# A change to a kernel

A Trainium2 kernel in raw Bass. Each change is traced through the code before it is run; then its result is given, and at the end why.

## The inputs

From the reference program:

~~~python
kernel_name = 'mk_lm_tower_d1_tok_ids1024_r4_9ceb83'
~~~

The reference program's inputs, by name, type and shape:

~~~text
x: int32 [8, 512]
L0_tok_W: float32 [50257, 256]
L0_tok_lora_A: float32 [8, 50257]
L0_tok_lora_B: float32 [256, 8]
L0_attn_W_Q: float32 [16, 256, 1]
L0_attn_W_K: float32 [16, 256, 1]
L0_attn_W_V: float32 [16, 256, 64]
L0_attn_W_O: float32 [256, 64, 16]
L0_ffn_W: float32 [256, 256]
L0_ffn_b: float32 [256]
L0_ffn_lora_down: float32 [4, 100]
L0_ffn_lora_up: float32 [50, 4]
L0_ffn_down_aux: float32 [100, 256]
L0_ffn_up_aux: float32 [256, 50]
~~~

## The kernel

This version passes the check below. Parts that the changes do not touch are left out, as marked.

~~~python
from contextlib import ExitStack
import concourse.bass as bass
from concourse import mybir
F32 = mybir.dt.float32
F32R = mybir.dt.float32r
I32 = mybir.dt.int32
ALU = mybir.AluOpType
ACT = mybir.ActivationFunctionType
P = 128
BATCHES = 8
C = 4
T = C * P
D = 256
KD = D // P
H = 16
E = 64
HE = H * E
PAIRS = HE // P
G = 4
HG = H // G
FEAT = 2
R = 8
COPIES = 4
QKV = HE + 2 * H
THIRD = QKV // 3
VLAST = HE - 2 * THIRD
ROW = D + R
LN_EPS = 1e-5
DEN_EPS = 1e-6
LORA_SCALE = 16.0 / 8.0
QUARTER_PI = 3.141592653589793 / 4
FACTORS = 4
N_THIRDS = 3 * C
C_CAUSAL, C_ONES, C_IDENT = 0, P, 2 * P
C_LO_K, C_LO_Q, C_HEAD, C_HALFPI = 3 * P, 3 * P + 1, 3 * P + 2, 3 * P + 2 + HG
C_EPS, C_POWER, C_TILE = C_HALFPI + 1, C_HALFPI + 2, C_HALFPI + 3
N_CONST = C_TILE + C
STEPS = [0, 4, 9, 12, 16, 20, 24, 28, 32]
AHEAD = [(0, 3), (1, 1), (1, 2), (1, 3), (2, 1), (2, 2), (2, 3), (3, 1), (3, 3)]
class Batch:
    def __init__(self, fixed, reg=None):
        self.fixed, self.reg = fixed, reg
        self.parity = fixed % 2
    def __add__(self, n):
        return Batch(self.fixed + n, self.reg)
    def times(self, n, k=0):
        v = self.fixed * n + k
        return v if self.reg is None else self.reg * (2 * n) + v
def third(b, n):
    if b.reg is None and b.fixed == 0:
        return (n, 2) if n < C else ((n - C) // 2, (n - C) % 2)
    return n // 3, n % 3
def done(b, per, k):
    return b.times(per, k)
def done_parity(b, per, k):
    v = (b.fixed // 2) * per + k
    return v if b.reg is None else b.reg * per + v
def tower(nc, idx, table, wqkv, wo, wff, ld_t, lu_t, da, ua_t, lb_t, bias, consts, out):
    with ExitStack() as ctx:
        def sb(name, shape, dt=F32):
            return ctx.enter_context(nc.sbuf_tensor(name, shape, dt))
        def sem(name):
            return ctx.enter_context(nc.semaphore(name))
        cst = sb("cst", [P, N_CONST])
        causal, ones, ident = (cst[:, o:o + P] for o in (C_CAUSAL, C_ONES, C_IDENT))
# ... lines 66 to 69 left out
        wqkv_hi, wqkv_lo = (sb(f"wqkv_{n}", [P, KD, QKV], F32R) for n in ("hi", "lo"))
        wo_hi, wo_lo = (sb(f"wo_{n}", [P, PAIRS, D], F32R) for n in ("hi", "lo"))
        wff_hi, wff_lo = (sb(f"wff_{n}", [P, KD, D], F32R) for n in ("hi", "lo"))
        lb_tiles = sb("lb_tiles", [P, C, D], F32R)
        bias_sb = sb("bias_sb", [P, D])
# ... lines 75 to 78 left out
        h2 = sb("h2", [P, C, D])
        y1, y2 = sb("y1", [P, C, D]), sb("y2", [P, C, D])
        y1_hi, y1_lo = (sb(f"y1_{n}", [P, KD, T], F32R) for n in ("hi", "lo"))
        y2_hi, y2_lo = (sb(f"y2_{n}", [P, KD, T], F32R) for n in ("hi", "lo"))
# ... lines 83 to 86 left out
        V = sb("V", [P, C, HE])
# ... lines 88 to 102 left out
        at_hi, at_lo = (sb(f"at_{n}", [P, PAIRS, C, P], F32R) for n in ("hi", "lo"))
        outb = sb("outb", [P, 2, C, D])
# ... lines 105 to 110 left out
        ps = ctx.enter_context(nc.psum_tensor("ps", [P, 8, 512], F32))
        heads_ps = ps[:, 0:2, :].rearrange("p a (b t) -> p (a b) t", t=P)
        proj_ps = [ps[:, 4 - i, :].rearrange("p (c n) -> p c n", n=D) for i in range(2)]
        def third_ps(n):
            return ps[:, 3 + (1 + n) % 2, 0:THIRD]
# ... lines 116 to 118 left out
        misc = ps[:, 7, :]
        misc_pair = misc.rearrange("p (c n) -> p c n", n=D)
# ... lines 121 to 137 left out
        s_yhi = [sem(f"y{i}_hi_ready") for i in (1, 2)]
# ... lines 139 to 150 left out
        s_keep = sem("h1_kept")
        s_omm, s_h2, s_h2b, s_ffmm, s_out = (
            sem(n) for n in ("proj_mm", "h2_ready", "h2_bias_added", "ffn_mm", "out_ready"))
        s_stored = [sem(f"stored{i}") for i in range(2)]
        def iterations(eng, run):
            run(Batch(0), True, False)
            with eng.Fori(0, (BATCHES - 2) // 2) as i:
                run(Batch(1, i), False, False)
                run(Batch(2, i), False, False)
            run(Batch(BATCHES - 1), False, True)
        def added(b, pairs):
            return done(b, 2, pairs + 2)
        block = ctx.enter_context(nc.Block())
        @block.sync
        def _(sp):
            for i in range(2):
                sp.sem_inc(s_stored[i], 16)
            sp.dma_start(idx_sb[:, :], idx).then_inc(s_idx, 16)
            for dst, src in ((raw_ld, ld_t), (raw_da, da), (raw_lu, lu_t), (raw_ua, ua_t)):
                sp.dma_start(dst[0:src.shape[0], 0:src.shape[1]], src).then_inc(s_factors, 16)
            sp.dma_start(raw_lb, lb_t).then_inc(s_lb, 16)
            sp.dma_start(raw_ff, wff.rearrange("(k p) n -> p k n", p=P)).then_inc(s_ff, 16)
            sp.dma_start(bias_sb[:, :], bias.partition_broadcast(P)).then_inc(s_bias, 16)
            sp.wait_ge(s_gather[0], 16 * C)
            sp.dma_start(raw_wo, wo.rearrange("(k p) n -> p k n", p=P)).then_inc(s_wo, 16)
            def store(b):
                sp.wait_ge(s_out, added(b, 2))
                rows = out[bass.ds(b.times(T), T), :].rearrange("(c p) n -> p c n", p=P)
                sp.dma_start(rows, outb[:, b.parity, :, :]).then_inc(s_stored[b.parity], 16)
            def run(b, first, last):
                if not first:
                    store(b + -1)
            iterations(sp, run)
            e = Batch(BATCHES - 1)
            for pair in range(2):
                sp.wait_ge(s_out, added(e, pair + 1))
                first_row = e.fixed * T + 2 * pair * P
                rows = out[first_row:first_row + 2 * P, :].rearrange("(c p) n -> p c n", p=P)
                sp.dma_start(rows, outb[:, e.parity, 2 * pair:2 * pair + 2, :]).then_inc(s_stored[e.parity], 16)
            for i in range(2):
                sp.wait_ge(s_stored[i], 16 * (BATCHES // 2 + 1 + i))
        @block.gpsimd
        def _(pool):
            def gather(b, fresh=False):
                if not fresh:
                    pool.wait_ge(s_h1, done(b + -2, 2, 2))
                nc.gpsimd.tensor_copy(idx_cur[:, b.parity, :], idx_sb[:, bass.ds(b.times(C), C)]).then_inc(s_idxc, 1)
                pool.wait_ge(s_idxc, done(b, 1, 1))
                nc.gpsimd.tensor_tensor(idx_seen[:, :], idx_cur[:, b.parity, :], idx_cur[:, b.parity, :], ALU.add)
                for c in range(C):
                    pool.indirect_dma_start(
                        out=emb[:, b.parity, c, :], out_offset=None, in_=table,
                        in_offset=bass.IndirectOffsetOnAxis(ap=idx_cur[:, b.parity, c:c + 1], axis=0),
                    ).then_inc(s_gather[b.parity], 16)
            def add_bias(b, pair):
                pool.wait_ge(s_h2, done(b, 2, pair + 1))
                if pair == 0:
                    pool.wait_ge(s_stored[b.parity], done_parity(b, 16, 16))
                c = slice(2 * pair, 2 * pair + 2)
                nc.gpsimd.tensor_tensor(outb[:, b.parity, c, :], h2[:, c, :],
                                        bias_sb[:, :].unsqueeze(1).to_broadcast([P, 2, D]),
                                        ALU.add).then_inc(s_h2b, 1)
            def norm_rstd(which, b, pair):
                pool.wait_ge(s_mv[which], done(b, 2, pair + 1))
                c = slice(2 * pair, 2 * pair + 2)
                cols = [cst[:, i:i + 1].to_broadcast([P, 2]) for i in (C_EPS, C_POWER)]
                nc.gpsimd.tensor_tensor(ln_ve[which][:, c], ln_mv[which][:, c, 1], cols[0],
                                        ALU.add).then_inc(s_ve[which], 1)
                pool.wait_ge(s_ve[which], done(b, 2, pair + 1))
                nc.gpsimd.tensor_tensor(ln_rstd[which][:, c], ln_ve[which][:, c], cols[1],
                                        ALU.pow).then_inc(s_rstd[which], 1)
# ... lines 222 to 232 left out
            def run(b):
                fixed = b.reg is None
                if not (fixed and b.fixed == BATCHES - 1):
                    norm_rstd(0, b + 1, 0)
                    norm_rstd(0, b + 1, 1)
                if not (fixed and b.fixed >= BATCHES - 2):
                    gather(b + 2)
                if not (fixed and b.fixed == 0):
                    norm_rstd(1, b + -1, 0)
                    norm_rstd(1, b + -1, 1)
                    add_bias(b + -1, 0)
                    add_bias(b + -1, 1)
# ... lines 245 to 249 left out
            for n in range(BATCHES - 2, BATCHES):
                run(Batch(n))
            e = Batch(BATCHES - 1)
            for pair in range(2):
                norm_rstd(1, e, pair)
                add_bias(e, pair)
        @block.tensor
        def _(pe):
            def mm(*args, **kw):
                return nc.tensor.matmul(*args, skip_group_check=True, **kw)
            def split_mm(dst, lhs, rhs, slabs):
                n = 0
                for k in range(slabs):
                    for x, w in ((0, 0), (1, 0), (0, 1)):
                        last = mm(dst, lhs(x, k), rhs(w, k), start=(n == 0), stop=(n == 3 * slabs - 1))
                        n += 1
                return last
            def low_rank():
                pe.wait_ge(s_factors, 16 * FACTORS)
                mm(misc[0:4, 0:D], raw_ld[0:100, 0:4], raw_da[0:100, :], start=True, stop=True).then_inc(s_low, 1)
                pe.wait_ge(s_lowc, 1)
                mm(misc[0:50, 0:D], raw_lu[0:4, 0:50], low1[0:4, :], start=True, stop=True).then_inc(s_low, 1)
                pe.wait_ge(s_lowc, 2)
                for k in range(KD):
                    last = mm(misc_pair[:, k, :], low2[0:50, k * P:(k + 1) * P], raw_ua[0:50, :],
                              start=(k == 0), stop=True)
                last.then_inc(s_low, 1)
            def turn(dst, src):
                for c in range(C):
                    last = nc.tensor.transpose(dst[:, c * P:(c + 1) * P], src(c), ident)
                return last
            def turn_a(b):
                pe.wait_ge(s_arep, done(b, 1, 1))
                nc.tensor.transpose(misc[:, 0:P], a_rep[:, :], ident).then_inc(s_atp, 1)
            def lora(b, pair):
                pe.wait_ge(s_ast, done(b, 1, 1))
                for i in range(2):
                    last = mm(misc_pair[:, i, :], a_stack[:, :], lb_tiles[:, 2 * pair + i, :], start=(i == 0),
                              stop=True)
                last.then_inc(s_lora, 1)
            def turn_y(which, y, b, pair):
                pe.wait_ge(s_y[which], done(b, 2, pair + 1))
                for i in range(2):
                    for k in range(KD):
                        j = k * 2 + i
                        last = nc.tensor.transpose(misc[:, j * P:(j + 1) * P], y[:, 2 * pair + i, k * P:(k + 1) * P],
                                                   ident)
                last.then_inc(s_ytp[which], 1)
            def qkv(b, n):
                parts, w = (y1_hi, y1_lo), (wqkv_hi, wqkv_lo)
                c, j = third(b, n)
                if n == 0 or (c, third(b, n - 1)[0]) == (2, 1):
                    pe.wait_ge(s_ylo[0], done(b, 2, c // 2 + 1))
                if n >= 2:
                    pe.wait_ge(s_vev, done(b, N_THIRDS, n - 1))
                elif b.reg is None and b.fixed == 1:
                    pe.wait_ge(s_vev, done(b + -1, N_THIRDS, N_THIRDS - 1 + n))
                elif b.reg is not None or b.fixed > 0:
                    pe.wait_ge(s_h2, done(b + -2, 2, n + 1))
                split_mm(third_ps(n), lambda x, k: parts[x][:, k, c * P:(c + 1) * P],
                         lambda x, k: w[x][:, k, j * THIRD:(j + 1) * THIRD], KD).then_inc(s_vmm, 1)
            def out_proj(b, first_slab, end_slab):
                if b.reg is None and b.fixed == 0 and first_slab == 0:
                    pe.wait_ge(s_wdone, 3)
                parts, w = (at_hi, at_lo), (wo_hi, wo_lo)
                for slab in range(first_slab, end_slab):
                    c, k = slab // PAIRS, slab % PAIRS
                    dst = proj_ps[c // 2][:, c % 2, :]
                    if k % (PAIRS // 2) == 0 or slab == first_slab:
                        pe.wait_ge(s_atlo, done(b, 2 * C, slab // (PAIRS // 2) + 1))
                    if c % 2 == 0 and k == 0:
                        if b.reg is not None or b.fixed < BATCHES - 1:
                            pe.wait_ge(s_vev, done(b + 1, N_THIRDS, N_THIRDS - 1 + c // 2))
                        else:
                            pe.wait_ge(s_h2, done(b + -1, 2, c // 2 + 1))
                    for x, v in ((0, 0), (1, 0), (0, 1)):
                        last = mm(dst, parts[x][:, k, c, :], w[v][:, k, :], start=(k == 0 and x + v == 0),
                                  stop=(k == PAIRS - 1 and v == 1))
                    if c % 2 == 1 and k == PAIRS - 1:
                        last.then_inc(s_omm, 1)
            def k_sums(b):
                pe.wait_ge(s_fk, done(b, 1, 1))
                mm(sums_ps, causal, fk[:, :, :].rearrange("p c n -> p (c n)"), start=True, stop=False)
                n = H * FEAT
                for c in range(C - 1):
                    later = C - 1 - c
                    last = mm(sums_ps[:, (c + 1) * n:C * n].rearrange("p (c n) -> p c n", n=n), ones,
                              fk[:, c, :].unsqueeze(1).to_broadcast([P, later, n]), start=False, stop=(c == C - 2))
                last.then_inc(s_cumk, 1)
            def turn_k(b):
                pe.wait_ge(s_krep, done(b, 1, 1))
                turn(kt_ps, lambda c: k_rep[:, c, :]).then_inc(s_ktp, 1)
            def turn_q(b):
                pe.wait_ge(s_qrep, done(b, 1, 1))
                turn(qt_ps, lambda c: q_rep[:, c, :]).then_inc(s_qtp, 1)
            def weights(b, c, g):
                n = c * G + g
                if n == 0:
                    pe.wait_ge(s_kgrp, done(b, 1, 1))
                    pe.wait_ge(s_qhead, done(b, 1, 1))
                if n >= 2:
                    pe.wait_ge(s_wts, done(b, C * G, n - 1))
                mm(ps[:, 5 + n % 2, :].rearrange("p (h t) -> p h t", t=P), k_group[:, g, c * P:(c + 1) * P],
                   q_head[:, :, c * P:(c + 1) * P], start=True, stop=True).then_inc(s_wmm, 1)
            def cross(b, c, half):
                if c > 0:
                    pe.wait_ge(s_atlo, done(b, 2 * C, 2 * c - 1 + half))
                    if half == 0:
                        pe.wait_ge(s_st, done(b, C - 1, c))
                    if (c, half) == (1, 0):
                        pe.wait_ge(s_qgrp, done(b, 1, 1))
                    for i in range(2):
                        mm(heads_ps[:, 4 * half + i:4 * half + 4:2, :], st[:, i * P:(i + 1) * P],
                           q_group[:, 2 * half:2 * half + 2, c * P:(c + 1) * P], start=(i == 0), stop=False)
                elif b.reg is not None or b.fixed > 0:
                    pe.wait_ge(s_atlo, done(b + -1, 2 * C, 2 * C - 1 + half))
            def state(b, c):
                if c > 0:
                    pe.wait_ge(s_stm, done(b, C - 1, c))
                for g in range(G):
                    last = mm(state_ps[32 * g:32 * (g + 1), :], k_rep[:, c, 32 * g:32 * (g + 1)],
                              V[:, c, g * HG * E:(g + 1) * HG * E], start=(c == 0), stop=True,
                              tile_position=(0, 32 * g))
                last.then_inc(s_stmm, 1)
            def attend(b, c, g):
                pe.wait_ge(s_wts, done(b, C * G, c * G + g + 1))
                if b.reg is None and b.fixed == 0 and g == 0:
                    pe.wait_ge(s_vev, C + 2 * (c + 1))
                for h in range(g * HG, (g + 1) * HG):
                    half = slice(64 * (h % 2), 64 * (h % 2) + 64)
                    opens = c == 0 and h % 8 < 2
                    last = mm(heads_ps[half, h // 2, :], V[:, c, h * E:(h + 1) * E], wts[:, c % 2, h, :],
                              start=opens, stop=(h % 8 >= 6))
                last.then_inc(s_at, 1)
            def ffn(b, pair):
                parts, w = (y2_hi, y2_lo), (wff_hi, wff_lo)
                pe.wait_ge(s_ylo[1], done(b, 2, pair + 1))
                for i in range(2):
                    t = (2 * pair + i) * P
                    last = split_mm(misc_pair[:, i, :], lambda x, k: parts[x][:, k, t:t + P],
                                    lambda x, k: w[x][:, k, :], KD)
                last.then_inc(s_ffmm, 1)
            misc_read = []
            def with_misc(step, *args, until):
                if misc_read:
                    pe.wait_ge(*misc_read.pop())
                step(*args)
                misc_read.append(until)
            def do_turn_a(b):
                with_misc(turn_a, b, until=(s_ast, done(b, 1, 1)))
            def do_lora(b, pair):
                with_misc(lora, b, pair, until=(s_h1, done(b, 2, pair + 1)))
            def do_turn_y(which, y, b, pair):
                with_misc(turn_y, which, y, b, pair, until=(s_ylo[which], done(b, 2, pair + 1)))
            def do_ffn(b, pair):
                with_misc(ffn, b, pair, until=(s_out, added(b, pair + 1)))
            with_misc(low_rank, until=(s_wff, 1))
# ... lines 407 to 418 left out
            def between(b, c, g, first, last):
                prev, nxt = b + -1, b + 1
                if not last and (c, g) == (0, 1):
                    do_turn_y(0, y1, nxt, 0)
                if not last and (c, g) == (1, 2):
                    do_turn_y(0, y1, nxt, 1)
                if not first:
                    if (c, g) == (2, 2):
                        do_turn_y(1, y2, prev, 0)
# ... lines 428 to 430 left out
                        do_ffn(prev, 0)
                if not last and (c, g) in AHEAD:
                    qkv(nxt, AHEAD.index((c, g)))
                if last and c > 0 and g % 2 == 1:
                    half = 2 * (c - 1) + g // 2
                    out_proj(b, half * PAIRS // 2, (half + 1) * PAIRS // 2)
                if not first and (c, g) == (3, 3):
                    do_ffn(prev, 1)
            def run(b, first, last):
                prev, nxt = b + -1, b + 1
                def step(i):
                    if first:
                        qkv(b, C + i)
                    else:
                        out_proj(prev, STEPS[i], STEPS[i + 1])
                if not first:
                    qkv(b, N_THIRDS - 3)
                    misc_read.append((s_out, added(b + -2, 2)))
                    qkv(b, N_THIRDS - 2)
                if not last:
                    do_turn_a(nxt)
                if not first:
                    qkv(b, N_THIRDS - 1)
                step(0)
                k_sums(b)
                turn_k(b)
                step(1)
                if not last:
                    do_lora(nxt, 0)
                turn_q(b)
                step(2)
                step(3)
                if not last:
                    do_lora(nxt, 1)
                step(4)
                weights(b, 0, 0)
                weights(b, 0, 1)
                step(5)
                for c in range(C):
                    cross(b, c, 0)
                    for half in range(2):
                        for i in range(2):
                            if half == 0:
                                weights(b, c, 2 + i)
                            elif c < C - 1:
                                weights(b, c + 1, i)
                        if c == 0:
                            step(6 + half)
                        between(b, c, 2 * half, first, last)
                        for g in (2 * half, 2 * half + 1):
                            attend(b, c, g)
                        if half == 0:
                            cross(b, c, 1)
                            if c < C - 1:
                                state(b, c)
                        between(b, c, 2 * half + 1, first, last)
                if not last:
                    misc_read.clear()
            iterations(pe, run)
            e = Batch(BATCHES - 1)
            out_proj(e, (C - 1) * PAIRS, C * PAIRS)
            do_turn_y(1, y2, e, 0)
            do_ffn(e, 0)
            do_turn_y(1, y2, e, 1)
            do_ffn(e, 1)
        @block.scalar
        def _(act):
            def copy(dst, src):
                return nc.scalar.activation(dst, src, ACT.Copy)
            def v_copy(b, n):
                act.wait_ge(s_vmm, done(b, N_THIRDS, n + 1))
                c, j = third(b, n)
                src = third_ps(n)
                if j < 2:
                    copy(V[:, c, j * THIRD:(j + 1) * THIRD], src).then_inc(s_vev, 1)
                else:
                    copy(V[:, c, 2 * THIRD:HE], src[:, 0:VLAST])
                    nc.scalar.activation(th[:, c, :], src[:, VLAST:THIRD], ACT.Tanh).then_inc(s_vev, 1)
            def features(b):
                th_whole = C if b.reg is None and b.fixed == 0 else N_THIRDS
                act.wait_ge(s_vev, done(b, N_THIRDS, th_whole))
                for f, ready, o in ((fk, s_fk, H), (fq, s_fq, 0)):
                    pairs = f[:, :, :].rearrange("p c (h f) -> p c h f", f=FEAT)
                    nc.scalar.activation(pairs[:, :, :, 0], th[:, :, o:o + H], ACT.Sin, scale=QUARTER_PI,
                                         bias=cst[:, C_HALFPI:C_HALFPI + 1])
                    nc.scalar.activation(pairs[:, :, :, 1], th[:, :, o:o + H], ACT.Sin,
                                         scale=QUARTER_PI).then_inc(ready, 1)
            def hi_of_turned(src, turned, ready, mixed_before):
                act.wait_ge(*turned)
                if mixed_before is not None:
                    act.wait_ge(*mixed_before)
                copy(round_hi[:, 0:src.shape[1]], src).then_inc(ready, 1)
            def k_groups(b):
                act.wait_ge(s_kmix, done(b, 1, 1))
                act.wait_ge(s_gzero, 1)
                for g in range(G):
                    rows = slice(32 * g, 32 * (g + 1))
                    last = copy(k_group[rows, g, :], k_mix[rows, :])
                last.then_inc(s_kgrp, 1)
            def q_groups(b):
                act.wait_ge(s_qmix, done(b, 1, 1))
                for g in range(G):
                    rows = slice(32 * g, 32 * (g + 1))
                    last = copy(q_group[rows, g, :], q_mix[rows, :])
                last.then_inc(s_qgrp, 1)
            def keep(b, first):
                if not first:
                    act.wait_ge(s_h2b, done(b + -1, 2, 2))
                    act.wait_ge(s_y[1], done(b + -1, 2, 2))
                copy(h2[:, :, :], h1[:, b.parity, :, :]).then_inc(s_keep, 1)
            def y_hi(which, hi, b, pair):
                act.wait_ge(s_ytp[which], done(b, 2, pair + 1))
                copy(hi[:, :, 2 * pair * P:2 * (pair + 1) * P], misc.rearrange("p (k t) -> p k t", k=KD))\
                    .then_inc(s_yhi[which], 1)
            def state_hi(b, c):
                act.wait_ge(s_stm, done(b, C - 1, c + 1))
                copy(st_hi[:, :], st_mask[:, :, :].rearrange("p h e -> p (h e)")).then_inc(s_sthi, 1)
            def heads_hi(b, c, half):
                act.wait_ge(s_at, done(b, C * G, c * G + 2 * half + 2))
                i = slice(4 * half, 4 * half + 4)
                copy(at_hi[:, i, c, :], heads_ps[:, i, :]).then_inc(s_athi, 1)
            act.dma_start(cst[:, :], consts).then_inc(s_cst, 16)
            act.wait_ge(s_factors, 16 * FACTORS)
            act.dma_start(raw_qkv, wqkv.rearrange("(k p) n -> p k n", p=P)).then_inc(s_wqkv, 16)
            act.wait_ge(s_cst, 16)
            nc.scalar.activation(rden[:, 0:1], cst[:, 0:1], ACT.Silu)
            act.wait_ge(s_lb2, 1)
            copy(round_hi[:, 0:D], lb2).then_inc(s_lbhi, 1)
            act.wait_ge(s_low, 1)
            copy(low1[0:4, :], misc[0:4, 0:D]).then_inc(s_lowc, 1)
            act.wait_ge(s_low, 2)
            copy(low2[0:50, :], misc[0:50, 0:D]).then_inc(s_lowc, 1)
# ... lines 563 to 572 left out
            def run(b, first, last):
                prev, nxt = b + -1, b + 1
                def left(*steps):
                    if first:
                        for i in steps:
                            v_copy(b, C + i)
                if not first:
                    v_copy(b, N_THIRDS - 3)
                    v_copy(b, N_THIRDS - 2)
                if not last:
                    hi_of_turned(misc[:, 0:P], (s_atp, done(nxt, 1, 1)), s_ahi, None)
                if not first:
                    v_copy(b, N_THIRDS - 1)
                features(b)
                left(0)
                hi_of_turned(kt_ps, (s_ktp, done(b, 1, 1)), s_khi, (s_ast, done(nxt if not last else b, 1, 1)))
                left(1)
                hi_of_turned(qt_ps, (s_qtp, done(b, 1, 1)), s_qhi, (s_kmix, done(b, 1, 1)))
                left(2)
                k_groups(b)
                left(3, 4)
                q_groups(b)
                left(5)
                for c in range(C):
                    def ahead(*slots):
                        if not last:
                            for n, place in enumerate(AHEAD):
                                if place[0] == c and place[1] in slots:
                                    v_copy(nxt, n)
                    if c == 0:
                        left(6)
                    heads_hi(b, c, 0)
                    if c < C - 1:
                        state_hi(b, c)
                    else:
                        if not first:
                            y_hi(1, y2_hi, prev, 1)
                        keep(b, first)
                    if c == 0:
                        if not last:
                            y_hi(0, y1_hi, nxt, 0)
                        left(7)
                    ahead(1, 2)
                    if c == 1 and not last:
                        y_hi(0, y1_hi, nxt, 1)
                    if c == 2 and not first:
                        y_hi(1, y2_hi, prev, 0)
                    heads_hi(b, c, 1)
                    ahead(3)
                    if c == 1 and first:
                        act.wait_ge(s_wo, 16)
                        copy(wo_hi[:, :, :], raw_wo).then_inc(s_whi, 1)
                        act.wait_ge(s_wff, 1)
                        copy(wff_hi[:, :, :], raw_ff).then_inc(s_whi, 1)
                if last:
                    y_hi(1, y2_hi, b, 0)
            iterations(act, run)
            y_hi(1, y2_hi, Batch(BATCHES - 1), 1)
        @block.vector
        def _(dve):
            tt = nc.vector.tensor_tensor
            def stack(dst, hi, whole, lo_rows):
                return nc.vector.scalar_tensor_tensor(dst, hi.bitcast(F32), lo_rows, whole, ALU.mult, ALU.add)
            def a_copies(b):
                dve.wait_ge(s_gather[b.parity], done_parity(b, 16 * C, 16 * C))
                nc.vector.tensor_copy(
                    a_rep[:, :].rearrange("p (c n r) -> p c n r", n=COPIES, r=R),
                    emb[:, b.parity, :, D:ROW].unsqueeze(2).to_broadcast([P, C, COPIES, R])).then_inc(s_arep, 1)
            def a_to_stack(b):
                dve.wait_ge(s_ahi, done(b, 1, 1))
                stack(a_stack[:, :], round_hi[:, 0:P], misc[:, 0:P], lo_k).then_inc(s_ast, 1)
            def add_lora(b, pair):
                dve.wait_ge(s_lora, done(b, 2, pair + 1))
                if b.reg is not None or b.fixed >= 2:
                    dve.wait_ge(s_keep, done(b + -2, 1, 1))
                tt(h1[:, b.parity, 2 * pair:2 * pair + 2, :], emb[:, b.parity, 2 * pair:2 * pair + 2, 0:D],
                   misc_pair, ALU.add).then_inc(s_h1, 1)
            def norm_stats(which, x, ready, b, pair):
                dve.wait_ge(*ready)
                tiles = range(2 * pair, 2 * pair + 2)
                for c in tiles:
                    last = nc.vector.bn_stats(ln[which][:, c, :], x[:, c, :])
                last.then_inc(s_stats[which], 1)
                dve.wait_ge(s_cst, 16)
                dve.wait_ge(s_stats[which], done(b, 2, pair + 1))
                for c in tiles:
                    last = nc.vector.bn_aggr(ln_mv[which][:, c, :], ln[which][:, c, :])
                last.then_inc(s_mv[which], 1)
            def norm_apply(which, x, y, b, pair):
                dve.wait_ge(s_rstd[which], done(b, 2, pair + 1))
                for c in range(2 * pair, 2 * pair + 2):
                    last = nc.vector.tensor_scalar(y[:, c, :], x[:, c, :], ln_mv[which][:, c, 0:1],
                                                   ln_rstd[which][:, c:c + 1], ALU.subtract, ALU.mult)
                last.then_inc(s_y[which], 1)
            def y_lo(which, hi, lo, b, pair):
                dve.wait_ge(s_yhi[which], done(b, 2, pair + 1))
                t = slice(2 * pair * P, 2 * (pair + 1) * P)
                tt(lo[:, :, t], misc.rearrange("p (k t) -> p k t", k=KD), hi[:, :, t].bitcast(F32),
                   ALU.subtract).then_inc(s_ylo[which], 1)
            def k_copies(b):
                dve.wait_ge(s_fk, done(b, 1, 1))
                nc.vector.tensor_copy(
                    k_rep[:, :, :].rearrange("p c (g n x) -> p (c g) n x", g=G, n=COPIES),
                    fk[:, :, :].rearrange("p c (g x) -> p (c g) x", g=G).unsqueeze(2)
                    .to_broadcast([P, C * G, COPIES, HG * FEAT])).then_inc(s_krep, 1)
            def q_over_den(b):
                dve.wait_ge(s_fq, done(b, 1, 1))
                dve.wait_ge(s_cumk, done(b, 1, 1))
                flat = lambda x: x[:, :, :].rearrange("p c n -> p (c n)")
                tt(flat(prod), flat(fq), sums_ps, ALU.mult).then_inc(s_prod, 1)
                dve.wait_ge(s_prod, done(b, 1, 1))
                pairs = flat(prod).rearrange("p (n f) -> p n f", f=FEAT)
                nc.vector.scalar_tensor_tensor(den[:, :], pairs[:, :, 0], DEN_EPS, pairs[:, :, 1], ALU.add,
                                               ALU.add).then_inc(s_den, 1)
                dve.wait_ge(s_den, done(b, 1, 1))
                nc.vector.reciprocal(rden[:, :], den[:, :]).then_inc(s_rden, 1)
# ... lines 689 to 696 left out
            def k_to_mix(b, first):
                dve.wait_ge(s_khi, done(b, 1, 1))
                if not first:
                    dve.wait_ge(s_kgrp, done(b + -1, 1, 1))
                stack(k_mix[:, :], round_hi[:, :], kt_ps, lo_k).then_inc(s_kmix, 1)
            def q_to_mix(b, first):
                dve.wait_ge(s_qhi, done(b, 1, 1))
                if not first:
                    dve.wait_ge(s_qgrp, done(b + -1, 1, 1))
                stack(q_mix[:, :], round_hi[:, :], qt_ps, lo_q).then_inc(s_qmix, 1)
            def q_heads(b):
                dve.wait_ge(s_qmix, done(b, 1, 1))
                for h in range(HG):
                    last = nc.vector.tensor_scalar(q_head[:, h, :], q_mix[:, :], cst[:, C_HEAD + h:C_HEAD + h + 1],
                                                   None, ALU.mult)
                last.then_inc(s_qhead, 1)
            def add_attention(b, pair):
                dve.wait_ge(s_omm, done(b, 2, pair + 1))
                dve.wait_ge(s_keep, done(b, 1, 1))
                h = h2[:, 2 * pair:2 * pair + 2, :]
                tt(h, h, proj_ps[pair], ALU.add).then_inc(s_h2, 1)
            def mask(b, c, g):
                n = c * G + g
                dve.wait_ge(s_wmm, done(b, C * G, n + 1))
                if c >= 2:
                    dve.wait_ge(s_at, done(b, C * G, n - 2 * G + 1))
                tt(wts[:, c % 2, g * HG:(g + 1) * HG, :], ps[:, 5 + n % 2, :].rearrange("p (h t) -> p h t", t=P),
                   causal.unsqueeze(1).to_broadcast([P, HG, P]), ALU.mult).then_inc(s_wts, 1)
            def mask_state(b, c):
                dve.wait_ge(s_stmm, done(b, C - 1, c + 1))
                tt(st_mask[:, :, :], state_ps.rearrange("p (h e) -> p h e", e=E),
                   cst[:, C_HEAD:C_HEAD + HG].unsqueeze(2).to_broadcast([P, HG, E]), ALU.mult).then_inc(s_stm, 1)
            def state_to_stack(b, c):
                dve.wait_ge(s_sthi, done(b, C - 1, c + 1))
                stack(st[:, :], st_hi[:, :], st_mask[:, :, :].rearrange("p h e -> p (h e)"), lo_k).then_inc(s_st, 1)
            def heads_lo(b, c, half):
                dve.wait_ge(s_athi, done(b, 2 * C, 2 * c + half + 1))
                i = slice(4 * half, 4 * half + 4)
                tt(at_lo[:, i, c, :], heads_ps[:, i, :], at_hi[:, i, c, :].bitcast(F32), ALU.subtract)\
                    .then_inc(s_atlo, 1)
            def add_ffn(b, pair):
                dve.wait_ge(s_ffmm, done(b, 2, pair + 1))
                dve.wait_ge(s_h2b, done(b, 2, pair + 1))
                o = outb[:, b.parity, 2 * pair:2 * pair + 2, :]
                tt(o, o, misc_pair, ALU.add).then_inc(s_out, 1)
            nc.vector.sem_inc(s_out, 2)
            b0 = Batch(0)
            dve.wait_ge(s_lb, 16)
            nc.vector.tensor_scalar(lb2, raw_lb, LORA_SCALE, None, ALU.mult).then_inc(s_lb2, 1)
            dve.wait_ge(s_cst, 16)
            dve.wait_ge(s_lbhi, 1)
# ... lines 748 to 754 left out
            dve.wait_ge(s_low, 3)
            tt(raw_ff, raw_ff, misc_pair, ALU.add).then_inc(s_wff, 1)
            def weight_lo(n, lo, whole, hi, slabs):
                dve.wait_ge(s_whi, n)
                return tt(lo[:, slabs, :], whole[:, slabs, :], hi[:, slabs, :].bitcast(F32), ALU.subtract)
# ... lines 760 to 771 left out
            def run(b, first, last):
                prev, nxt = b + -1, b + 1
                x1 = h1[:, nxt.parity, :, :]
                def stats(which, pair):
                    if which == 0 and not last:
                        norm_stats(0, x1, (s_h1, done(nxt, 2, pair + 1)), nxt, pair)
                    if which == 1 and not first:
                        norm_stats(1, h2, (s_h2, done(prev, 2, pair + 1)), prev, pair)
                def apply(which, pair):
                    if which == 0 and not last:
                        norm_apply(0, x1, y1, nxt, pair)
                    if which == 1 and not first:
                        norm_apply(1, h2, y2, prev, pair)
                def lo(which, pair):
                    if which == 0 and not last:
                        y_lo(0, y1_hi, y1_lo, nxt, pair)
                    if which == 1 and not first:
                        y_lo(1, y2_hi, y2_lo, prev, pair)
# ... lines 790 to 804 left out
                for c in range(C):
# ... lines 806 to 832 left out
                    else:
                        lo(1, 1)
                        if first:
                            weight_lo(3, wff_lo, raw_ff, wff_hi, slice(0, KD)).then_inc(s_wdone, 1)
                    if c == 3 and last:
                        add_attention(b, 0)
                        norm_stats(1, h2, (s_h2, done(b, 2, 1)), b, 0)
                    heads_lo(b, c, 1)
                    if c == 0:
                        stats(0, 1)
                    if c == 1:
                        stats(1, 0)
                    if c == 2:
                        apply(1, 1)
                        if first:
                            weight_lo(2, wo_lo, raw_wo, wo_hi, slice(PAIRS // 2, PAIRS)).then_inc(s_wdone, 1)
                    if c == 3 and not first:
                        add_ffn(prev, 0)
                        add_ffn(prev, 1)
                    if c == 3 and last:
                        norm_apply(1, h2, y2, b, 0)
            iterations(dve, run)
            e = Batch(BATCHES - 1)
            add_attention(e, 1)
            norm_stats(1, h2, (s_h2, done(e, 2, 2)), e, 1)
            y_lo(1, y2_hi, y2_lo, e, 0)
            norm_apply(1, h2, y2, e, 1)
            add_ffn(e, 0)
            y_lo(1, y2_hi, y2_lo, e, 1)
            add_ffn(e, 1)
def constants():
    import numpy as np
    a = np.zeros((P, N_CONST), np.float32)
    row = np.arange(P)
    a[:, C_CAUSAL:C_CAUSAL + P] = row[:, None] <= row[None, :]
    a[:, C_ONES:C_ONES + P] = 1
    a[:, C_IDENT:C_IDENT + P] = np.eye(P)
    copy = row // (HG * FEAT) % COPIES
    a[:, C_LO_K] = -1.0 * (copy >= 2)
    a[:, C_LO_Q] = -1.0 * (copy % 2)
    for h in range(HG):
        a[:, C_HEAD + h] = row // FEAT % HG == h
    for c in range(C):
        a[:, C_TILE + c] = row // (COPIES * R) == c
    a[:, C_HALFPI] = np.pi / 2
    a[:, C_EPS] = LN_EPS
    a[:, C_POWER] = -0.5
    return a
def kernel(x, L0_tok_W, L0_tok_lora_A, L0_tok_lora_B, L0_attn_W_Q, L0_attn_W_K, L0_attn_W_V, L0_attn_W_O,
# ... lines 882 to 885 left out
    layout = {
# ... lines 887 to 896 left out
        "lb_t": np.tile(np.asarray(L0_tok_lora_B).T, (C * COPIES, 1)),
# ... lines 898 to 902 left out
    for name, a in layout.items():
        a = np.ascontiguousarray(a)
        arrays[f"in_{name}"] = a
        args.append(nc.dram_tensor(f"in_{name}", a.shape, mybir.dt.from_np(a.dtype), kind="ExternalInput").ap())
    args.append(nc.dram_tensor("out_h", (BATCHES * T, D), F32, kind="ExternalOutput").ap())
# ... lines 908 to 911 left out
~~~

## The check

Each version is built for the chip and then run in the instruction-level simulator with its race detector on. The run must end, and the outputs must be finite and agree with the reference within bounds. A version can fail by a data race, a semaphore race, a deadlock, NaN or inf, wrong values, a read of memory that it has not written, or a refusal by the build. The simulator fills memory that was never written with NaN and refuses most reads of bytes that still belong to an earlier tile.

## Change 1, to the kernel above

~~~diff
--- before.py
+++ after.py
@@ -55,6 +55,10 @@
 def done_parity(b, per, k):
     v = (b.fixed // 2) * per + k
     return v if b.reg is None else b.reg * per + v
+def tiles(b, part, last_parts=True):
+    if last_parts and b.reg is None and b.fixed == BATCHES - 1:
+        return (slice(0, 2), slice(2, 3), slice(3, 4))[part]
+    return slice(2 * part, 2 * part + 2)
 def tower(nc, idx, table, wqkv, wo, wff, ld_t, lu_t, da, ua_t, lb_t, bias, consts, out):
     with ExitStack() as ctx:
         def sb(name, shape, dt=F32):
@@ -158,6 +162,15 @@
                 run(Batch(1, i), False, False)
                 run(Batch(2, i), False, False)
             run(Batch(BATCHES - 1), False, True)
+        def is_end(b):
+            return b.reg is None and b.fixed == BATCHES - 1
+        def turned(which, b):
+            return ps[:, 5, :] if which == 1 and is_end(b) else misc
+        def turned_part(which, b, c):
+            return turned(which, b).rearrange("p (k t) -> p k t", k=KD)[:, :, 0:(c.stop - c.start) * P]
+        def fed(b, part):
+            bank = (6, 7, 3)[part] if is_end(b) else 7
+            return ps[:, bank, :].rearrange("p (c n) -> p c n", n=D)
         def added(b, pairs):
             return done(b, 2, pairs + 2)
         block = ctx.enter_context(nc.Block())
@@ -182,13 +195,13 @@
                     store(b + -1)
             iterations(sp, run)
             e = Batch(BATCHES - 1)
-            for pair in range(2):
-                sp.wait_ge(s_out, added(e, pair + 1))
-                first_row = e.fixed * T + 2 * pair * P
-                rows = out[first_row:first_row + 2 * P, :].rearrange("(c p) n -> p c n", p=P)
-                sp.dma_start(rows, outb[:, e.parity, 2 * pair:2 * pair + 2, :]).then_inc(s_stored[e.parity], 16)
+            for part in range(3):
+                sp.wait_ge(s_out, added(e, part + 1))
+                c = tiles(e, part)
+                rows = out[e.fixed * T + c.start * P:e.fixed * T + c.stop * P, :].rearrange("(c p) n -> p c n", p=P)
+                sp.dma_start(rows, outb[:, e.parity, c, :]).then_inc(s_stored[e.parity], 16)
             for i in range(2):
-                sp.wait_ge(s_stored[i], 16 * (BATCHES // 2 + 1 + i))
+                sp.wait_ge(s_stored[i], 16 * (BATCHES // 2 + 1 + 2 * i))
         @block.gpsimd
         def _(pool):
             def gather(b, fresh=False):
@@ -206,14 +219,14 @@
                 pool.wait_ge(s_h2, done(b, 2, pair + 1))
                 if pair == 0:
                     pool.wait_ge(s_stored[b.parity], done_parity(b, 16, 16))
-                c = slice(2 * pair, 2 * pair + 2)
+                c = tiles(b, pair)
                 nc.gpsimd.tensor_tensor(outb[:, b.parity, c, :], h2[:, c, :],
-                                        bias_sb[:, :].unsqueeze(1).to_broadcast([P, 2, D]),
+                                        bias_sb[:, :].unsqueeze(1).to_broadcast([P, c.stop - c.start, D]),
                                         ALU.add).then_inc(s_h2b, 1)
             def norm_rstd(which, b, pair):
                 pool.wait_ge(s_mv[which], done(b, 2, pair + 1))
-                c = slice(2 * pair, 2 * pair + 2)
-                cols = [cst[:, i:i + 1].to_broadcast([P, 2]) for i in (C_EPS, C_POWER)]
+                c = tiles(b, pair, which == 1)
+                cols = [cst[:, i:i + 1].to_broadcast([P, c.stop - c.start]) for i in (C_EPS, C_POWER)]
                 nc.gpsimd.tensor_tensor(ln_ve[which][:, c], ln_mv[which][:, c, 1], cols[0],
                                         ALU.add).then_inc(s_ve[which], 1)
                 pool.wait_ge(s_ve[which], done(b, 2, pair + 1))
@@ -250,9 +263,9 @@
             for n in range(BATCHES - 2, BATCHES):
                 run(Batch(n))
             e = Batch(BATCHES - 1)
-            for pair in range(2):
-                norm_rstd(1, e, pair)
-                add_bias(e, pair)
+            for part in range(3):
+                norm_rstd(1, e, part)
+                add_bias(e, part)
         @block.tensor
         def _(pe):
             def mm(*args, **kw):
@@ -289,11 +302,12 @@
                 last.then_inc(s_lora, 1)
             def turn_y(which, y, b, pair):
                 pe.wait_ge(s_y[which], done(b, 2, pair + 1))
-                for i in range(2):
+                c = tiles(b, pair, which == 1)
+                for i in range(c.stop - c.start):
                     for k in range(KD):
                         j = k * 2 + i
-                        last = nc.tensor.transpose(misc[:, j * P:(j + 1) * P], y[:, 2 * pair + i, k * P:(k + 1) * P],
-                                                   ident)
+                        last = nc.tensor.transpose(turned(which, b)[:, j * P:(j + 1) * P],
+                                                   y[:, c.start + i, k * P:(k + 1) * P], ident)
                 last.then_inc(s_ytp[which], 1)
             def qkv(b, n):
                 parts, w = (y1_hi, y1_lo), (wqkv_hi, wqkv_lo)
@@ -325,7 +339,7 @@
                     for x, v in ((0, 0), (1, 0), (0, 1)):
                         last = mm(dst, parts[x][:, k, c, :], w[v][:, k, :], start=(k == 0 and x + v == 0),
                                   stop=(k == PAIRS - 1 and v == 1))
-                    if c % 2 == 1 and k == PAIRS - 1:
+                    if k == PAIRS - 1 and (c % 2 == 1 or (c == 2 and b.reg is None and b.fixed == BATCHES - 1)):
                         last.then_inc(s_omm, 1)
             def k_sums(b):
                 pe.wait_ge(s_fk, done(b, 1, 1))
@@ -384,10 +398,10 @@
             def ffn(b, pair):
                 parts, w = (y2_hi, y2_lo), (wff_hi, wff_lo)
                 pe.wait_ge(s_ylo[1], done(b, 2, pair + 1))
-                for i in range(2):
-                    t = (2 * pair + i) * P
-                    last = split_mm(misc_pair[:, i, :], lambda x, k: parts[x][:, k, t:t + P],
-                                    lambda x, k: w[x][:, k, :], KD)
+                tiles_of = tiles(b, pair)
+                for c in range(tiles_of.start, tiles_of.stop):
+                    last = split_mm(fed(b, pair)[:, c - tiles_of.start, :],
+                                    lambda x, k: parts[x][:, k, c * P:(c + 1) * P], lambda x, k: w[x][:, k, :], KD)
                 last.then_inc(s_ffmm, 1)
             misc_read = []
             def with_misc(step, *args, until):
@@ -420,8 +434,6 @@
                 prev, nxt = b + -1, b + 1
                 if not last and (c, g) == (0, 1):
                     do_turn_y(0, y1, nxt, 0)
-                if not last and (c, g) == (1, 2):
-                    do_turn_y(0, y1, nxt, 1)
                 if not first:
                     if (c, g) == (2, 2):
                         do_turn_y(1, y2, prev, 0)
@@ -431,6 +443,8 @@
                         do_ffn(prev, 0)
                 if not last and (c, g) in AHEAD:
                     qkv(nxt, AHEAD.index((c, g)))
+                if not last and (c, g) == (1, 2):
+                    do_turn_y(0, y1, nxt, 1)
                 if last and c > 0 and g % 2 == 1:
                     half = 2 * (c - 1) + g // 2
                     out_proj(b, half * PAIRS // 2, (half + 1) * PAIRS // 2)
@@ -488,11 +502,14 @@
                     misc_read.clear()
             iterations(pe, run)
             e = Batch(BATCHES - 1)
+            turn_y(1, y2, e, 0)
             out_proj(e, (C - 1) * PAIRS, C * PAIRS)
-            do_turn_y(1, y2, e, 0)
-            do_ffn(e, 0)
-            do_turn_y(1, y2, e, 1)
-            do_ffn(e, 1)
+            ffn(e, 0)
+            turn_y(1, y2, e, 1)
+            pe.wait_ge(*misc_read.pop())
+            ffn(e, 1)
+            turn_y(1, y2, e, 2)
+            ffn(e, 2)
         @block.scalar
         def _(act):
             def copy(dst, src):
@@ -540,8 +557,8 @@
                 copy(h2[:, :, :], h1[:, b.parity, :, :]).then_inc(s_keep, 1)
             def y_hi(which, hi, b, pair):
                 act.wait_ge(s_ytp[which], done(b, 2, pair + 1))
-                copy(hi[:, :, 2 * pair * P:2 * (pair + 1) * P], misc.rearrange("p (k t) -> p k t", k=KD))\
-                    .then_inc(s_yhi[which], 1)
+                c = tiles(b, pair, which == 1)
+                copy(hi[:, :, c.start * P:c.stop * P], turned_part(which, b, c)).then_inc(s_yhi[which], 1)
             def state_hi(b, c):
                 act.wait_ge(s_stm, done(b, C - 1, c + 1))
                 copy(st_hi[:, :], st_mask[:, :, :].rearrange("p h e -> p (h e)")).then_inc(s_sthi, 1)
@@ -624,10 +641,9 @@
                         copy(wo_hi[:, :, :], raw_wo).then_inc(s_whi, 1)
                         act.wait_ge(s_wff, 1)
                         copy(wff_hi[:, :, :], raw_ff).then_inc(s_whi, 1)
-                if last:
-                    y_hi(1, y2_hi, b, 0)
             iterations(act, run)
-            y_hi(1, y2_hi, Batch(BATCHES - 1), 1)
+            for part in range(3):
+                y_hi(1, y2_hi, Batch(BATCHES - 1), part)
         @block.vector
         def _(dve):
             tt = nc.vector.tensor_tensor
@@ -649,25 +665,27 @@
                    misc_pair, ALU.add).then_inc(s_h1, 1)
             def norm_stats(which, x, ready, b, pair):
                 dve.wait_ge(*ready)
-                tiles = range(2 * pair, 2 * pair + 2)
-                for c in tiles:
+                part = tiles(b, pair, which == 1)
+                for c in range(part.start, part.stop):
                     last = nc.vector.bn_stats(ln[which][:, c, :], x[:, c, :])
                 last.then_inc(s_stats[which], 1)
                 dve.wait_ge(s_cst, 16)
                 dve.wait_ge(s_stats[which], done(b, 2, pair + 1))
-                for c in tiles:
+                for c in range(part.start, part.stop):
                     last = nc.vector.bn_aggr(ln_mv[which][:, c, :], ln[which][:, c, :])
                 last.then_inc(s_mv[which], 1)
             def norm_apply(which, x, y, b, pair):
                 dve.wait_ge(s_rstd[which], done(b, 2, pair + 1))
-                for c in range(2 * pair, 2 * pair + 2):
+                part = tiles(b, pair, which == 1)
+                for c in range(part.start, part.stop):
                     last = nc.vector.tensor_scalar(y[:, c, :], x[:, c, :], ln_mv[which][:, c, 0:1],
                                                    ln_rstd[which][:, c:c + 1], ALU.subtract, ALU.mult)
                 last.then_inc(s_y[which], 1)
             def y_lo(which, hi, lo, b, pair):
                 dve.wait_ge(s_yhi[which], done(b, 2, pair + 1))
-                t = slice(2 * pair * P, 2 * (pair + 1) * P)
-                tt(lo[:, :, t], misc.rearrange("p (k t) -> p k t", k=KD), hi[:, :, t].bitcast(F32),
+                c = tiles(b, pair, which == 1)
+                t = slice(c.start * P, c.stop * P)
+                tt(lo[:, :, t], turned_part(which, b, c), hi[:, :, t].bitcast(F32),
                    ALU.subtract).then_inc(s_ylo[which], 1)
             def k_copies(b):
                 dve.wait_ge(s_fk, done(b, 1, 1))
@@ -713,8 +731,10 @@
             def add_attention(b, pair):
                 dve.wait_ge(s_omm, done(b, 2, pair + 1))
                 dve.wait_ge(s_keep, done(b, 1, 1))
-                h = h2[:, 2 * pair:2 * pair + 2, :]
-                tt(h, h, proj_ps[pair], ALU.add).then_inc(s_h2, 1)
+                c = tiles(b, pair)
+                h = h2[:, c, :]
+                tt(h, h, proj_ps[c.start // 2][:, c.start % 2:c.start % 2 + c.stop - c.start, :],
+                   ALU.add).then_inc(s_h2, 1)
             def mask(b, c, g):
                 n = c * G + g
                 dve.wait_ge(s_wmm, done(b, C * G, n + 1))
@@ -737,8 +757,9 @@
             def add_ffn(b, pair):
                 dve.wait_ge(s_ffmm, done(b, 2, pair + 1))
                 dve.wait_ge(s_h2b, done(b, 2, pair + 1))
-                o = outb[:, b.parity, 2 * pair:2 * pair + 2, :]
-                tt(o, o, misc_pair, ALU.add).then_inc(s_out, 1)
+                c = tiles(b, pair)
+                o = outb[:, b.parity, c, :]
+                tt(o, o, fed(b, pair)[:, 0:c.stop - c.start, :], ALU.add).then_inc(s_out, 1)
             nc.vector.sem_inc(s_out, 2)
             b0 = Batch(0)
             dve.wait_ge(s_lb, 16)
@@ -838,6 +859,8 @@
                         add_attention(b, 0)
                         norm_stats(1, h2, (s_h2, done(b, 2, 1)), b, 0)
                     heads_lo(b, c, 1)
+                    if c == 3 and last:
+                        norm_apply(1, h2, y2, b, 0)
                     if c == 0:
                         stats(0, 1)
                     if c == 1:
@@ -848,18 +871,22 @@
                             weight_lo(2, wo_lo, raw_wo, wo_hi, slice(PAIRS // 2, PAIRS)).then_inc(s_wdone, 1)
                     if c == 3 and not first:
                         add_ffn(prev, 0)
+                        if last:
+                            add_attention(b, 1)
+                            norm_stats(1, h2, (s_h2, done(b, 2, 2)), b, 1)
                         add_ffn(prev, 1)
-                    if c == 3 and last:
-                        norm_apply(1, h2, y2, b, 0)
             iterations(dve, run)
             e = Batch(BATCHES - 1)
-            add_attention(e, 1)
-            norm_stats(1, h2, (s_h2, done(e, 2, 2)), e, 1)
             y_lo(1, y2_hi, y2_lo, e, 0)
             norm_apply(1, h2, y2, e, 1)
+            add_attention(e, 2)
+            norm_stats(1, h2, (s_h2, done(e, 2, 3)), e, 2)
+            y_lo(1, y2_hi, y2_lo, e, 1)
             add_ffn(e, 0)
-            y_lo(1, y2_hi, y2_lo, e, 1)
+            norm_apply(1, h2, y2, e, 2)
+            y_lo(1, y2_hi, y2_lo, e, 2)
             add_ffn(e, 1)
+            add_ffn(e, 2)
 def constants():
     import numpy as np
     a = np.zeros((P, N_CONST), np.float32)
~~~

### Trace

**1. Hunks in order.**
- `tiles`: for batch 7, parts become tiles 0:2, 2:3, 3:4.
- `turned`, `turned_part`, `fed`: for batch 7 the y2 transposes go to bank 5 and the ffn outputs to banks 6, 7, 3.
- SP: three final stores; final `s_stored[i]` target `16 * (5 + 2 * i)`.
- Pool `add_bias`, `norm_rstd`: slices from `tiles`; tail runs three parts.
- `turn_y`: destination `turned`, count from `tiles`.
- `out_proj`: extra `s_omm` increment at c == 2 of batch 7.
- `ffn`: destination `fed`.
- `between`: `do_turn_y(0, y1, nxt, 1)` moves behind `qkv` at (1, 2).
- PE tail: no `with_misc`; one `misc_read.pop()` before `ffn(e, 1)`.
- ACT `y_hi`: reads `turned_part`; three calls after the loop.
- DVE `norm_stats`, `norm_apply`, `y_lo`, `add_attention`, `add_ffn`: slices from `tiles`; last-batch order rewritten.

**2. Counts.** With `done(7, 2, k) = 14 + k`, `s_omm` reaches 15 at c = 1, 16 at c = 2, 17 at c = 3, matching `add_attention` parts 0, 1, 2. `s_h2`, `s_y[1]`, `s_ytp[1]`, `s_yhi[1]`, `s_ylo[1]`, `s_ffmm`, `s_h2b` each get three increments, 15 to 17. `s_out` starts at 2; `added(e, part + 1)` is 17, 18, 19. `s_stored[1]`: 16 at the start, batches 1, 3, 5, then three stores, 7 × 16 = 112 = `16 * (4 + 1 + 2)`. `s_stored[0]` stays 80. The which = 0 calls with `nxt` = batch 7 cannot split, since `last_parts` is false. The counts agree.

**3. The swap at (1, 2).** `AHEAD.index((1, 2))` is 2, so `qkv(nxt, 2)` has c = 0 and needs `s_ylo[0]` pair 0 only. The wait for pair 1 comes at n = 6, (2, 3), after the transposes. On ACT, `ahead(1, 2)` at c = 1 precedes `y_hi(0, y1_hi, nxt, 1)`, the same order PE now uses. No cycle arises.

**4. Bank 5 between parts.** Is `turn_y(1, y2, e, 1)` safe against the readers of part 0? `ffn(e, 0)` precedes it and holds `pe.wait_ge(s_ylo[1], 15)`; `y_lo` itself waited on `s_yhi`. Part 2 is likewise behind `ffn(e, 1)`, waiting on 16. Against the last `mask` on bank 5 (n = 14): `attend(b, 3, 3)` waited `s_wts` ≥ `done(b, 16, 16)` earlier on PE. With one tile, j = 0, 2 writes columns 0:128 and 256:384; `turned_part` views the bank as [2, 256] and takes 0:128 of each, exactly those columns.

**5. Banks 6 and 7.** Bank 6's last mask (n = 15) is covered by the same `s_wts` wait. Bank 7: the last `with_misc` call in the last run is `do_ffn(prev, 1)`, which leaves `(s_out, added(6, 2))` = 16; `misc_read.clear()` is skipped when `last`. The pop waits for `add_ffn(prev, 1)`, the last reader of `misc_pair`, before `ffn(e, 1)`. That wait closes it.

**6. Bank 3, `ffn(e, 2)`.** `proj_ps[1]` is `ps[:, 3, :]`. `ffn(e, 2)` writes columns 0:256 after `s_ylo[1]` ≥ 17, which follows `norm_apply(…, 2)`, which follows the statistics on `s_h2` ≥ 17, raised by `add_attention(e, 2)`. Both readers of bank 3 have finished by then.

**7. Bank 3, `add_attention(b, 1)` against the tail `out_proj`.** For part 1, `c = slice(2, 3)`, so DVE reads `proj_ps[1][:, 0:1, :]`: bank 3, columns 0:256, all partitions. Its waits are `s_omm` ≥ 16 and `s_keep`. The value 16 now comes at slab 23, issued in `between(b, 3, 3)` (half = 5, slabs 20 to 23). The tail call `out_proj(e, 24, 32)` has c = 3 and writes `proj_ps[1][:, 1, :]`: bank 3, columns 256:512. Is that write ordered against the DVE read?

Write after read: the waits in `out_proj` at c = 3 are `s_atlo` ≥ `done(b, 8, 7)` at slab 24 and `done(b, 8, 8)` at slab 28. The `s_h2` wait stands under `c % 2 == 0 and k == 0` and does not run. Both `s_atlo` values come from `heads_lo` calls for c = 3; `heads_lo(b, c, 1)` is before `add_attention(b, 1)` on DVE. `turn_y(1, y2, e, 0)` just ahead waits `s_y[1]` ≥ 15, raised by `norm_apply(1, h2, y2, b, 0)`, also placed before `add_attention(b, 1)`. `do_ffn(prev, 1)` at (3, 3) pops an `s_out` wait of at most `added(prev, 1)` = 15, raised by `add_ffn(prev, 0)`, the line directly before the read. No PE wait before slab 24 depends on `s_h2` ≥ 16.

Read after write: the DVE read waits for 16, while slabs 24 to 31 signal only 17. So neither side waits for the other. In the earlier version `add_attention(e, 1)` waited for 16 raised at slab 31, so the whole bank was quiet.

The Trainium skill, page "PSUM — Partial Sum Buffer", states that two engines on one bank and quadrant collide even on disjoint columns, and that PSUM is to be guarded by bank and quadrant, not by address. Here 24 matmuls write bank 3 while DVE may read it. Overlap is likely in time too: after `norm_apply`, PE runs four transposes and then the matmuls, while DVE runs `add_ffn(prev, 0)` and then the read. The `start=True` at slab 24 clears only written-bits, so tile 2's finished data survive; the fault is the unordered bank access.

**8. Cycle check of the tail.** DVE: `add_ffn(prev, 0)` needs `s_ffmm` 13, issued in PE's loop. `add_ffn(prev, 1)` needs 14 from `do_ffn(prev, 1)`, which waits on `s_out` from `add_ffn(prev, 0)` and on `s_ylo[1]` 14 from `lo(1, 1)`, both earlier. Pool `norm_rstd(1, e, 1)` needs `s_mv[1]` 16, raised inside the DVE run; `add_bias(e, 0)` needs `s_stored[1]` ≥ 64, met by the store of batch 5. PE `turn_y(e, 1)` needs `norm_apply(e, 1)`, which follows `y_lo(e, 0)`; `ffn(e, 1)` needs `y_lo(e, 1)`, behind `add_attention(e, 2)` and `s_omm` 17, already issued. `turn_y(e, 2)` needs `norm_apply(e, 2)`, behind `add_ffn(e, 0)`, whose inputs are earlier. Every wait can be met. Lines 428 to 430 and 790 to 832 are left out and are not relied on.

**9. Other buffers.** `h2` tile 2: `add_bias(e, 1)` waits `s_h2` 16 and reads tile 2 only, disjoint from `add_attention(e, 2)` writing tile 3. `y2` tile 2: `norm_apply(e, 1)` follows `lo(1, 1)` of batch 6, which came after that batch's transposes. `y2_hi` tiles 2 and 3: `ffn(prev, 1)` precedes `turn_y(e, 0)` on PE, and `y_hi` waits on `s_ytp`. `outb` parts are stored only after their own `s_out` value.

**10. Weighing.** Counts, shapes, banks 5, 6, 7 and the wait graph close. One pair does not: the DVE read of bank 3, columns 0:256, in `add_attention(b, 1)` and the matmuls of slabs 24 to 31 into columns 256:512 lack any ordering on every schedule. The remaining doubt is whether the detector reports disjoint columns of one bank. The forecast is a data race by PSUM bank conflict in the last batch.

Verdict before the run: it fails with a data race (chance of passing: 22 in 100).

### Result

The version failed with a data race.

~~~text
PsumBankConflict: PSUM bank conflict (core 0): PE WRITE(ps) and the earlier DVE READ(ps) both use PSUM bank 3, partitions 0-31, and nothing orders them: the earlier instruction is DVE instruction #625 and engine PE is only synchronized with DVE instructions through #624.
Prior Instruction I-3580 : DVE TensorTensor wait:S[h1_kept]>=8 out=[dt.float32@h2_set+512:[[1024, 128], [1, 256]]] in=[dt.float32@h2_set+512:[[1024, 128], [1, 256]], dt.float32@ps_set+1536:[[4096, 128], [1, 256]]] op=AluOpType.add  update:S[h2_ready]++1
Current Instruction I-2232 :  PE Matmult wait:S[at_lo_ready]>=63 out=[dt.float32@ps_set+1792:[[4096, 128], [1, 256]]] in=[dt.float32r@wo_hi_set:[[2048, 128], [1, 256]], dt.float32r@at_hi_set+384:[[4096, 128], [1, 128]]] start_tensor_calc=True stop_tensor_calc=False tile_size=(128, 128) tile_position=(0, 0) 
~~~

## Trying a fix

Step 7 found this pair: DVE #625 reads `ps_set+1536` in `add_attention(b, 1)`, while slab 24, with `at_lo_ready` at 63, writes `ps_set+1792` in bank 3. PE is ordered only through #624. The tail's `out_proj` has to wait until `s_h2` reaches 16, the read's own increment.

~~~diff
--- before.py
+++ after.py
@@ -504,4 +504,5 @@
             e = Batch(BATCHES - 1)
             turn_y(1, y2, e, 0)
+            pe.wait_ge(s_h2, done(e, 2, 2))
             out_proj(e, (C - 1) * PAIRS, C * PAIRS)
             ffn(e, 0)
~~~

`s_h2` reaches 16 only when the bank 3 read has completed, so slabs 24 to 31 follow it. No cycle forms: that read needs slab 23 and `add_ffn(prev, 0)`, both supplied before this wait. The next increment, to 17, needs `s_omm` 17 and so comes after the wait. Banks 5, 6 and 7 close by their existing waits. The remaining risk is a second fault hidden by this one, perhaps resting on left-out lines. Chance of passing: 90 in 100.

The patched version passed the check.

The run confirms that waiting for `s_h2` at 16 before the tail `out_proj` removes the conflict and leaves no fault that the check reports; the patched version was not run on a chip. The patch cures the fault. The only overlap that it rules out is that of slabs 24 to 31 with the tile 2 read, which the bank rule forbids; by the message's #624, PE was already ordered after the DVE work before that read. The same wait could stand inside `out_proj` at the last batch's slab 24.

## Why change 1 failed

The rule that decides the case comes from the Trainium skill, "PSUM — Partial Sum Buffer": two engines on one bank and quadrant collide even on disjoint columns. Before the change, an `s_omm` count of 16 in the last batch came at slab 31, after every projection write to that bank. By that page, an overlap on a chip raises `PSUM_COLLISION` and the reader mostly gets wrong data.

The trace in hindsight. The forecast was right, and step 7 decided it. One sentence of step 7 is false, the timing behind "Overlap is likely": `add_ffn(prev, 0)` does not run beside the four transposes, because `do_ffn(prev, 1)` waits for it and PE issues those 12 matmuls before `turn_y(1, y2, e, 0)` and slab 24. The message reports a missing order, not an overlap in time. The doubt in step 10, whether the check reports disjoint columns of one bank, is settled: it does. Step 7's "at most `added(prev, 1)` = 15" and step 8's placing of `lo(1, 1)` lean on lines partly left out of `between` and the DVE `run`, so step 8's claim that those lines are not relied on is false; the message's #624 agrees with the former. The patched version's pass bears out that the wait for `s_h2` at 16 can be met.

To carry over. When a change splits a consumer so that it reads part of a PSUM bank on an earlier semaphore count, list the matmuls still to be issued into the same bank and quadrants and look for a wait between them and the read. Disjoint columns of one bank and quadrant do not protect them.
